# A change to a kernel

A Trainium2 kernel in Tile. Each change is traced through the code before it is run; then its result is given, and at the end why.

## The inputs

From the reference program:

~~~python
kernel_name = 'mk_macaron_d2_jaxref_r8_bc55f7'
~~~

The reference program's inputs, by name, type and shape:

~~~text
L0_attn_x: float32 [8, 512, 128]
L0_attn_Wq: float32 [1024, 128]
L0_attn_Wk: float32 [1024, 128]
L0_attn_Wv: float32 [1024, 128]
L0_attn_Wo: float32 [128, 1024]
L0_attn_bo: float32 [128]
L0_ffn_w_gate: float32 [352, 128]
L0_ffn_w_up: float32 [352, 128]
L0_ffn_w_down: float32 [128, 352]
L1_attn_w_qkv: float32 [6, 128, 384]
L1_attn_w_out: float32 [6, 128, 128]
L1_attn_b_out: float32 [6, 128]
L1_attn_gamma: float32 [6, 128]
L1_attn_beta: float32 [6, 128]
L1_ffn_Wg: float32 [8, 128]
L1_ffn_W1: float32 [8, 256, 128]
L1_ffn_W2: float32 [8, 256, 128]
L1_ffn_W3: float32 [8, 128, 256]
~~~

## The kernel

This version passes the check below.

~~~python
from contextlib import ExitStack
import concourse.bass as bass
from concourse import mybir
from concourse._compat import with_exitstack
from concourse.masks import make_identity
F32 = mybir.dt.float32
I32 = mybir.dt.int32
AF = mybir.ActivationFunctionType
ALU = mybir.AluOpType
AX = mybir.AxisListType
PSUM = bass.MemoryType.PSUM
P = 128
D = 128
NB = 8
TT = 512
NC = TT // P
GT = 4
HEADS, DH = 16, 64
NPAIR = HEADS // 2
FI = 352
FK = [(0, 128), (128, 128), (256, 96)]
BLOCK = 16
E = 8
HID = 256
DEPTH = 6
EPS = 1e-5
EXP_BITS = 0x7F800000
MAGIC = 1.5 * 2.0**22
TOWARD_ZERO = 1.0 - 2.0**-23
@with_exitstack
def macaron_kernel(
    ctx: ExitStack,
    tc,
    x_in: bass.AP,
    wqT: bass.AP,
    wkT: bass.AP,
    wvT: bass.AP,
    woT: bass.AP,
    bo: bass.AP,
    w_gate: bass.AP,
    w_up: bass.AP,
    w_down: bass.AP,
    w_qkv: bass.AP,
    w_vT: bass.AP,
    w_out: bass.AP,
    b_out: bass.AP,
    gammaT: bass.AP,
    betaT: bass.AP,
    wgT: bass.AP,
    w1T: bass.AP,
    w2T: bass.AP,
    w3T: bass.AP,
    out: bass.AP,
):
    nc = tc.nc
    const = ctx.enter_context(tc.tile_pool(name="const", bufs=1))
    stat = ctx.enter_context(tc.tile_pool(name="stat", bufs=2))
    norm = ctx.enter_context(tc.tile_pool(name="norm", bufs=3))
    route = ctx.enter_context(tc.tile_pool(name="route", bufs=2))
    misc = ctx.enter_context(tc.tile_pool(name="misc", bufs=1, space=PSUM))
    ident = const.tile([P, P], F32, name="ident")
    make_identity(nc, ident)
    eps = const.tile([P, 1], F32, name="eps")
    nc.vector.memset(eps, EPS)
    idx8 = const.tile([P, E], F32, name="idx8")
    for e in range(E):
        nc.vector.memset(idx8[:, e : e + 1], float(e - E))
    xs = []
    for t in range(NB):
        xt = const.tile([P, NC, D], F32, name=f"x{t}", tag=f"x{t}")
        xs.append(xt)
    def load_x(t):
        nc.sync.dma_start(xs[t], x_in[t].rearrange("(c p) d -> p c d", p=P))
    load_x(0)
    NW = 3 * P + 3 * P + FI
    wraw = const.tile([P, NW], F32, name="wraw")
    nc.vector.memset(wraw[:, 2 * P : 3 * P], 0.0)
    nc.vector.memset(wraw[:, 5 * P : 6 * P], 0.0)
    for i, w in enumerate((w_gate, w_up)):
        for r, (k0, kn) in enumerate(FK):
            col = (3 * i + r) * P
            nc.scalar.dma_start(wraw[:kn, col : col + P], w[k0 : k0 + kn, :])
    nc.scalar.dma_start(wraw[:, 6 * P :], w_down)
    for t in range(1, NB):
        load_x(t)
    def load(name, shape, src, engine):
        w = const.tile(shape, F32, name=name, tag=name)
        engine.dma_start(w, src)
        return w
    wq_sb = load("wq_sb", [P, HEADS * DH], wqT, nc.sync)
    wk_sb = load("wk_sb", [P, HEADS * DH], wkT, nc.sync)
    wv_sb = load("wv_sb", [P, HEADS * DH], wvT, nc.sync)
    wo_sb = load("wo_sb", [P, NPAIR, D], woT.rearrange("(k p) m -> p k m", p=P), nc.sync)
    bo_sb = load("bo_sb", [P, D], bo.partition_broadcast(P), nc.sync)
    wg_sb = load("wg_sb", [P, E], wgT, nc.sync)
    w1_sb = load("w1_sb", [P, E, HID], w1T, nc.sync)
    w2_sb = load("w2_sb", [P, E, HID], w2T, nc.sync)
    w3_sb = load(
        "w3_sb", [P, E, HID // P, D], w3T.rearrange("e (k p) d -> p e k d", p=P), nc.sync
    )
    wqkv_sb = load("wqkv_sb", [P, DEPTH, 2 * D], w_qkv[:, :, : 2 * D].rearrange("l d c -> d l c"), nc.sync)
    wvT_sb = load("wvT_sb", [P, DEPTH, D], w_vT.rearrange("l d c -> d l c"), nc.sync)
    wout_sb = load("wout_sb", [P, DEPTH, D], w_out.rearrange("l d c -> d l c"), nc.sync)
    bout_sb = load("bout_sb", [P, DEPTH, D], b_out.partition_broadcast(P), nc.sync)
    gamma_sb = load("gamma_sb", [P, DEPTH], gammaT, nc.sync)
    beta_sb = load("beta_sb", [P, DEPTH], betaT, nc.sync)
    def ln_stats(tiles):
        n = len(tiles) * NC
        st = stat.tile([P, n, 6], F32, name="st", tag="st")
        mv = stat.tile([P, n, 2], F32, name="mv", tag="mv", bufs=3)
        for i, xt in enumerate(tiles):
            for c in range(NC):
                nc.vector.bn_stats(st[:, i * NC + c, :], xt[:, c, :])
        for i in range(n):
            nc.vector.bn_aggr(mv[:, i, :], st[:, i, :])
        sd = stat.tile([P, n], F32, name="sd", tag="sd")
        nc.scalar.activation(sd, mv[:, :, 1], AF.Sqrt, bias=eps)
        rstd = stat.tile([P, n], F32, name="rstd", tag="rstd", bufs=3)
        nc.vector.reciprocal(rstd, sd)
        return mv, rstd
    def ln_apply(dst, xt, stats, i):
        mv, rstd = stats
        for c in range(NC):
            k = i * NC + c
            nc.vector.tensor_scalar(
                dst[:, c, :], xt[:, c, :], mv[:, k, 0:1], rstd[:, k : k + 1],
                ALU.subtract, ALU.mult,
            )
    def transpose4(src, name):
        ps = misc.tile([P, TT], F32, name=name, tag="misc")
        for c in range(NC):
            nc.tensor.transpose(ps[:, c * P : (c + 1) * P], src[:, c, :], ident)
        return ps
    def ln_transposed(dst, xt, stats, i):
        xh = norm.tile([P, NC, D], F32, name="xh", tag="xh")
        ln_apply(xh, xt, stats, i)
        ps = transpose4(xh, "xhT")
        nc.scalar.copy(dst, ps)
    def quantize(pool, src, tag, n):
        nb = n // BLOCK
        bc = [P, nb, BLOCK]
        def blocks(t):
            return t.rearrange("p (n k) -> p n k", k=BLOCK)
        sc = pool.tile([P, nb], F32, name=f"{tag}_sc", tag=f"{tag}_sc")
        nc.vector.tensor_reduce(sc, blocks(src), AX.X, ALU.max, apply_absolute_value=True)
        nc.vector.tensor_scalar(sc, sc, 1.0 / 6.0, 1e-12, ALU.mult, ALU.max)
        rs = pool.tile([P, nb], F32, name=f"{tag}_rs", tag=f"{tag}_rs")
        nc.vector.reciprocal(rs, sc)
        xn = pool.tile([P, n], F32, name=f"{tag}_xn", tag=f"{tag}_xn")
        nc.vector.tensor_tensor(blocks(xn), blocks(src), rs[:, :, None].to_broadcast(bc), ALU.mult)
        mg = pool.tile([P, n], F32, name=f"{tag}_mg", tag=f"{tag}_mg")
        nc.vector.tensor_scalar(
            mg.bitcast(I32), xn.bitcast(I32), EXP_BITS, None, ALU.bitwise_and
        )
        nc.vector.tensor_scalar(mg, mg, 1.0, MAGIC, ALU.max, ALU.mult)
        nc.vector.scalar_tensor_tensor(xn, xn, TOWARD_ZERO, mg, ALU.mult, ALU.add)
        nc.vector.tensor_tensor(xn, xn, mg, ALU.subtract)
        xq = pool.tile([P, n], F32, name=f"{tag}_xq", tag=f"{tag}_xq")
        nc.gpsimd.tensor_tensor(blocks(xq), blocks(xn), sc[:, :, None].to_broadcast(bc), ALU.mult)
        return xq
    wgu = const.tile([P, 2, FI], F32, name="wgu")
    wdn = const.tile([P, 3, D], F32, name="wdn")
    with tc.tile_pool(name="wq4", bufs=1) as wpool:
        wq4 = quantize(wpool, wraw, "w4", NW)
        for i in range(2):
            ps = misc.tile([P, TT], F32, name="wT", tag="misc")
            for r, (k0, kn) in enumerate(FK):
                col = (3 * i + r) * P
                nc.tensor.transpose(
                    ps[:, k0 : k0 + kn], wq4[:kn, col : col + P], ident[:kn, :kn]
                )
            nc.scalar.copy(wgu[:, i, :], ps[:, :FI])
        ps = misc.tile([P, TT], F32, name="wdT", tag="misc")
        for r, (k0, kn) in enumerate(FK):
            nc.tensor.transpose(
                ps[:kn, r * D : (r + 1) * D], wq4[:, 6 * P + k0 : 6 * P + k0 + kn], ident
            )
        nc.scalar.copy(wdn[:, 0:2, :].rearrange("p r d -> p (r d)"), ps[:, : 2 * D])
        nc.scalar.copy(wdn[:96, 2, :], ps[:96, 2 * D : 3 * D])
    def ffn4(ph):
        with tc.tile_pool(name=f"f{ph}_sb", bufs=2) as sb, tc.tile_pool(
            name=f"f{ph}_gu", bufs=2, space=PSUM
        ) as ps_gu, tc.tile_pool(name=f"f{ph}_t", bufs=3, space=PSUM) as ps_t:
            stats = {}
            def hidden(t):
                if t % GT == 0:
                    stats[t // GT] = ln_stats(xs[t : t + GT])
                xh = norm.tile([P, NC, D], F32, name="xh", tag="xh")
                ln_apply(xh, xs[t], stats[t // GT], t % GT)
                xq = quantize(sb, xh.rearrange("p c d -> p (c d)"), "x4", NC * D)
                pst = ps_t.tile([P, TT], F32, name="xqT_ps", tag="t")
                for c in range(NC):
                    nc.tensor.transpose(
                        pst[:, c * P : (c + 1) * P], xq[:, c * D : (c + 1) * D], ident
                    )
                xqT = sb.tile([P, TT], F32, name="xqT", tag="xqT")
                nc.scalar.copy(xqT, pst)
                h = sb.tile([P, NC, FI], F32, name="h", tag="h")
                for c in range(NC):
                    pg = ps_gu.tile([P, FI], F32, name="pg", tag="pg")
                    pu = ps_gu.tile([P, FI], F32, name="pu", tag="pu")
                    lhsT = xqT[:, c * P : (c + 1) * P]
                    nc.tensor.matmul(pg, lhsT, wgu[:, 0, :], start=True, stop=True)
                    nc.tensor.matmul(pu, lhsT, wgu[:, 1, :], start=True, stop=True)
                    sg = sb.tile([P, FI], F32, name="sg", tag="sg")
                    nc.scalar.activation(sg, pg, AF.Silu)
                    nc.vector.tensor_tensor(h[:, c, :], sg, pu, ALU.mult)
                return h
            def down(t, h):
                hq = quantize(sb, h.rearrange("p c f -> p (c f)"), "h4", NC * FI)
                hqT = sb.tile([P, 3, TT], F32, name="hqT", tag="hqT")
                for r, (k0, kn) in enumerate(FK):
                    pst = ps_t.tile([P, TT], F32, name="hqT_ps", tag="t")
                    for c in range(NC):
                        nc.tensor.transpose(
                            pst[:kn, c * P : (c + 1) * P],
                            hq[:, c * FI + k0 : c * FI + k0 + kn],
                            ident,
                        )
                    nc.scalar.copy(hqT[:kn, r, :], pst[:kn, :])
                py = ps_t.tile([P, NC, D], F32, name="py", tag="t")
                for c in range(NC):
                    for r, (k0, kn) in enumerate(FK):
                        nc.tensor.matmul(
                            py[:, c, :],
                            hqT[:kn, r, c * P : (c + 1) * P],
                            wdn[:kn, r, :],
                            start=(r == 0),
                            stop=(r == 2),
                        )
                nc.vector.scalar_tensor_tensor(xs[t], py, 0.5, xs[t], ALU.mult, ALU.add)
            h = hidden(0)
            for t in range(NB):
                ahead = hidden(t + 1) if t + 1 < NB else None
                down(t, h)
                h = ahead
    def attention():
        scale = DH**-0.5
        with tc.tile_pool(name="a_sb", bufs=2) as sb, tc.tile_pool(
            name="a_sc", bufs=2, space=PSUM
        ) as ps_s, tc.tile_pool(name="a_pt", bufs=2, space=PSUM) as ps_p, tc.tile_pool(
            name="a_o", bufs=1, space=PSUM
        ) as ps_o:
            stats, hTs, oTs = {}, {}, {}
            qTs, kTs, vs, pos, sums, rs = {}, {}, {}, {}, {}, {}
            probs, probsT = {}, {}
            NPT = NB * NPAIR
            def prepare(b):
                if b % GT == 0:
                    stats[b // GT] = ln_stats(xs[b : b + GT])
                hTs[b] = sb.tile([P, TT], F32, name="hT", tag="hT")
                ln_transposed(hTs[b], xs[b], stats[b // GT], b % GT)
                nc.gpsimd.tensor_tensor(
                    xs[b], xs[b], bo_sb[:, None, :].to_broadcast([P, NC, D]), ALU.add
                )
                oTs[b] = sb.tile([P, NPAIR, TT], F32, name="oT", tag="oT")
            def cols(g):
                return slice(g % NPAIR * P, (g % NPAIR + 1) * P)
            def project_q(g):
                ps = misc.tile([P, TT], F32, name="pq", tag="misc")
                nc.tensor.matmul(ps, wq_sb[:, cols(g)], hTs[g // NPAIR], start=True, stop=True)
                qTs[g] = sb.tile([P, TT], F32, name="qT", tag="qT")
                nc.scalar.mul(qTs[g], ps, scale)
            def project_k(g):
                ps = misc.tile([P, TT], F32, name="pk", tag="misc")
                nc.tensor.matmul(ps, wk_sb[:, cols(g)], hTs[g // NPAIR], start=True, stop=True)
                kTs[g] = sb.tile([P, TT], F32, name="kT", tag="kT")
                nc.scalar.copy(kTs[g], ps)
            def project_v(g):
                ps = misc.tile([P, NC, P], F32, name="pv", tag="misc")
                hT = hTs[g // NPAIR]
                for c in range(NC):
                    nc.tensor.matmul(
                        ps[:, c, :], hT[:, c * P : (c + 1) * P], wv_sb[:, cols(g)],
                        start=True, stop=True,
                    )
                vs[g] = sb.tile([P, NC, P], F32, name="v", tag="v", bufs=3)
                nc.scalar.copy(vs[g], ps)
            def scores(g, c):
                if c == 0:
                    sums[g] = sb.tile([P, NC * 2], F32, name="sums", tag="sums")
                ps = ps_s.tile([P, 2, TT], F32, name="pS", tag="pS")
                for j in range(2):
                    rows = slice(j * DH, (j + 1) * DH)
                    nc.tensor.matmul(
                        ps[:, j, :], qTs[g][rows, c * P : (c + 1) * P], kTs[g][rows, :],
                        start=True, stop=True,
                    )
                probs[g, c] = ps
            def softmax(g, c):
                ps = probs[g, c]
                nmax = sb.tile([P, 2], F32, name="nmax", tag="nmax", bufs=4)
                nc.vector.tensor_reduce(nmax, ps, AX.X, ALU.max, negate=True)
                pe = sb.tile([P, 2, TT], F32, name="pe", tag="pe", bufs=3)
                for j in range(2):
                    nc.scalar.activation(
                        pe[:, j, :], ps[:, j, :], AF.Exp, bias=nmax[:, j : j + 1],
                        accum_out=sums[g][:, 2 * c + j : 2 * c + j + 1],
                    )
                probs[g, c] = pe
            def transposes(g, c):
                half = c // 2
                if c % 2 == 0:
                    probsT[g, half] = sb.tile([P, 2, NC, 2 * P], F32, name="aT", tag="aT", bufs=4)
                pe = probs.pop((g, c))
                for j in range(2):
                    ps = ps_p.tile([P, NC, P], F32, name="pT", tag="pT")
                    for k in range(NC):
                        nc.tensor.transpose(ps[:, k, :], pe[:, j, k * P : (k + 1) * P], ident)
                    dst = probsT[g, half][:, j, :, c % 2 * P : (c % 2 + 1) * P]
                    if j == 1 and c == 3:
                        nc.scalar.copy(dst, ps)
                    else:
                        nc.vector.tensor_copy(dst, ps)
            def times_v(g, half):
                if half == 0:
                    pos[g] = ps_o.tile([P, TT], F32, name="po", tag="po")
                aT = probsT.pop((g, half))
                for k in range(NC):
                    for j in range(2):
                        rows = slice(j * DH, (j + 1) * DH)
                        nc.tensor.matmul(
                            pos[g][rows, half * 2 * P : (half + 1) * 2 * P],
                            vs[g][:, k, rows], aT[:, j, k, :],
                            start=(k == 0), stop=(k == NC - 1),
                        )
            def spread(g):
                rsum = sb.tile([P, NC * 2], F32, name="rsum", tag="rsum")
                nc.vector.tensor_scalar(rsum, sums.pop(g), 1e-10, None, ALU.add)
                nc.vector.reciprocal(rsum, rsum)
                wide = sb.tile([P, NC, P], F32, name="wide", tag="wide", bufs=1)
                nc.gpsimd.tensor_copy(
                    wide.rearrange("p c (j d) -> p (c j) d", d=DH),
                    rsum[:, :, None].to_broadcast([P, NC * 2, DH]),
                )
                ps = transpose4(wide, "pr")
                rs[g] = sb.tile([P, TT], F32, name="r", tag="r", bufs=1)
                nc.scalar.copy(rs[g], ps)
            def finish(g):
                b, pr = divmod(g, NPAIR)
                nc.vector.tensor_tensor(oTs[b][:, pr, :], pos.pop(g), rs.pop(g), ALU.mult)
            def project_out(b):
                py = misc.tile([P, NC, D], F32, name="py", tag="misc")
                for c in range(NC):
                    for k in range(NPAIR):
                        nc.tensor.matmul(
                            py[:, c, :], oTs[b][:, k, c * P : (c + 1) * P], wo_sb[:, k, :],
                            start=(k == 0), stop=(k == NPAIR - 1),
                        )
                nc.vector.tensor_tensor(xs[b], py, xs[b], ALU.add)
            prepare(0)
            project_q(0)
            project_k(0)
            project_v(0)
            pe_order = ExitStack()
            pe_order.enter_context(tc.manual_schedule(engines={mybir.EngineType.PE}))
            for g in range(NPT + 1):
                new, old, nxt = g < NPT, g > 0, g + 1 < NPT
                if new:
                    scores(g, 0)
                    scores(g, 1)
                    softmax(g, 0)
                    softmax(g, 1)
                if nxt:
                    project_q(g + 1)
                if old:
                    transposes(g - 1, 2)
                    times_v(g - 1, 0)
                    transposes(g - 1, 3)
                if nxt:
                    project_k(g + 1)
                if new:
                    scores(g, 2)
                    scores(g, 3)
                    softmax(g, 2)
                    softmax(g, 3)
                if old:
                    spread(g - 1)
                if new:
                    transposes(g, 0)
                if old:
                    times_v(g - 1, 1)
                    finish(g - 1)
                if new:
                    transposes(g, 1)
                if nxt:
                    project_v(g + 1)
                if old and g % NPAIR == 0:
                    project_out(g // NPAIR - 1)
                if g % NPAIR == NPAIR - 3 and g // NPAIR + 1 < NB:
                    prepare(g // NPAIR + 1)
            pe_order.close()
    def first_max(G, n, m, oh):
        bc = [P, n, E]
        idx = idx8[:, None, :].to_broadcast(bc)
        nc.vector.tensor_reduce(m, G, AX.X, ALU.max)
        nc.vector.tensor_tensor(oh, G, m[:, :, None].to_broadcast(bc), ALU.is_equal)
        nc.vector.tensor_tensor(oh, oh, idx, ALU.mult)
        first = route.tile([P, n], F32, name="first", tag="first")
        nc.vector.tensor_reduce(first, oh, AX.X, ALU.min)
        nc.vector.tensor_tensor(oh, idx, first[:, :, None].to_broadcast(bc), ALU.is_equal)
    def moe_route(tiles):
        n = len(tiles) * NC
        bc = [P, n, E]
        stats = ln_stats(tiles)
        hT = route.tile([P, len(tiles), TT], F32, name="mhT", tag="mhT")
        for i, xt in enumerate(tiles):
            ln_transposed(hT[:, i, :], xt, stats, i)
        pg = misc.tile([P, n, E], F32, name="pgate", tag="misc")
        for k in range(n):
            i, c = divmod(k, NC)
            nc.tensor.matmul(
                pg[:, k, :], hT[:, i, c * P : (c + 1) * P], wg_sb, start=True, stop=True
            )
        G = route.tile(bc, F32, name="G", tag="G")
        nc.vector.tensor_copy(G, pg)
        m1 = route.tile([P, n], F32, name="m1", tag="m1")
        m2 = route.tile([P, n], F32, name="m2", tag="m2")
        oh1 = route.tile(bc, F32, name="oh1", tag="oh1")
        oh2 = route.tile(bc, F32, name="oh2", tag="oh2")
        first_max(G, n, m1, oh1)
        nc.vector.scalar_tensor_tensor(G, oh1, -3.0e38, G, ALU.mult, ALU.add)
        first_max(G, n, m2, oh2)
        nc.vector.tensor_tensor(m2, m2, m1, ALU.subtract)
        nc.scalar.activation(m2, m2, AF.Exp)
        nc.vector.tensor_scalar(m1, m2, 1.0, None, ALU.add)
        nc.vector.reciprocal(m1, m1)
        nc.vector.tensor_scalar(m1, m1, 0.5, None, ALU.mult)
        nc.vector.tensor_tensor(m2, m2, m1, ALU.mult)
        w = route.tile(bc, F32, name="wexp", tag="wexp")
        nc.vector.tensor_tensor(w, oh1, m1[:, :, None].to_broadcast(bc), ALU.mult)
        nc.vector.tensor_tensor(oh2, oh2, m2[:, :, None].to_broadcast(bc), ALU.mult)
        nc.vector.tensor_tensor(w, w, oh2, ALU.add)
        return hT, w
    def moe(ph, last):
        NH = HID // P
        with tc.tile_pool(name=f"m{ph}_sb", bufs=3) as sb, tc.tile_pool(
            name=f"m{ph}_h", bufs=2, space=PSUM
        ) as ps_h, tc.tile_pool(name=f"m{ph}_y", bufs=2, space=PSUM) as ps_y:
            def hidden(rhs, e):
                gT = sb.tile([P, NH, TT], F32, name="gT", tag="gT")
                for k in range(NH):
                    cols = slice(k * P, (k + 1) * P)
                    p1 = ps_h.tile([P, TT], F32, name="p1", tag="p1")
                    nc.tensor.matmul(p1, w1_sb[:, e, cols], rhs, start=True, stop=True)
                    p2 = ps_h.tile([P, TT], F32, name="p2", tag="p2")
                    nc.tensor.matmul(p2, w2_sb[:, e, cols], rhs, start=True, stop=True)
                    s = sb.tile([P, TT], F32, name="s", tag="s")
                    nc.scalar.activation(s, p1, AF.Silu)
                    nc.vector.tensor_tensor(gT[:, k, :], s, p2, ALU.mult)
                return gT
            def combine(t, e, gT, w):
                xt = xs[t]
                py = ps_y.tile([P, NC, D], F32, name="pym", tag="pym")
                for c in range(NC):
                    for k in range(NH):
                        nc.tensor.matmul(
                            py[:, c, :], gT[:, k, c * P : (c + 1) * P], w3_sb[:, e, k, :],
                            start=(k == 0), stop=(k == NH - 1),
                        )
                for c in range(NC):
                    kc = (t % GT) * NC + c
                    nc.vector.scalar_tensor_tensor(
                        xt[:, c, :], py[:, c, :], w[:, kc, e : e + 1], xt[:, c, :],
                        ALU.mult, ALU.add,
                    )
                if last and e == E - 1:
                    nc.sync.dma_start(out[t].rearrange("(c p) d -> p c d", p=P), xt)
            behind = None
            for t in range(NB):
                if t % GT == 0:
                    hT, w = moe_route(xs[t : t + GT])
                for e in range(E):
                    hidden_done = hidden(hT[:, t % GT, :], e)
                    if behind is not None:
                        combine(*behind)
                    behind = (t, e, hidden_done, w)
            combine(*behind)
    def linear_attention():
        with tc.tile_pool(name="l_y", bufs=1) as ypool, tc.tile_pool(
            name="l_sb", bufs=6
        ) as sb, tc.tile_pool(name="l_big", bufs=5, space=PSUM) as ps_b, tc.tile_pool(
            name="l_small", bufs=2, space=PSUM
        ) as ps_m:
            def layer(l, batches, ys):
                wq_l = wqkv_sb[:, l, 0:D]
                wk_l = wqkv_sb[:, l, D : 2 * D]
                stats = ln_stats([ys[b] for b in batches])
                hTs, eqs, rqs, eks, rks, ms = [], [], [], [], [], []
                for i, b in enumerate(batches):
                    y = ys[b]
                    xh = norm.tile([P, NC, D], F32, name="xh", tag="xh")
                    ln_apply(xh, y, stats, i)
                    ph = ps_b.tile([P, TT], F32, name="ph", tag="big")
                    for c in range(NC):
                        nc.tensor.transpose(ph[:, c * P : (c + 1) * P], xh[:, c, :], ident)
                    hT = sb.tile([P, TT], F32, name="lhT", tag="hT")
                    nc.scalar.activation(
                        hT, ph, AF.Identity,
                        scale=gamma_sb[:, l : l + 1], bias=beta_sb[:, l : l + 1],
                    )
                    hTs.append(hT)
                    nc.gpsimd.tensor_tensor(
                        y, y, bout_sb[:, l, None, :].to_broadcast([P, NC, D]), ALU.add
                    )
                for hT in hTs:
                    pq = ps_b.tile([P, TT], F32, name="lpq", tag="big")
                    nc.tensor.matmul(pq, wq_l, hT, start=True, stop=True)
                    nmq = sb.tile([P, 1], F32, name="nmq", tag="nmq")
                    nc.vector.tensor_reduce(nmq, pq, AX.X, ALU.max, negate=True)
                    eq = sb.tile([P, TT], F32, name="eq", tag="eq")
                    sq = sb.tile([P, 1], F32, name="sq", tag="sq")
                    nc.scalar.activation(eq, pq, AF.Exp, bias=nmq, accum_out=sq)
                    rq = sb.tile([P, 1], F32, name="rq", tag="rq")
                    nc.vector.reciprocal(rq, sq)
                    eqs.append(eq)
                    rqs.append(rq)
                    pk = ps_b.tile([P, NC, D], F32, name="lpk", tag="big")
                    for c in range(NC):
                        nc.tensor.matmul(
                            pk[:, c, :], hT[:, c * P : (c + 1) * P], wk_l, start=True, stop=True
                        )
                    nmk = sb.tile([P, NC], F32, name="nmk", tag="nmk")
                    nc.vector.tensor_reduce(nmk, pk, AX.X, ALU.max, negate=True)
                    ek = sb.tile([P, NC, D], F32, name="ek", tag="ek")
                    sk = sb.tile([P, NC], F32, name="sk", tag="sk")
                    for c in range(NC):
                        nc.scalar.activation(
                            ek[:, c, :], pk[:, c, :], AF.Exp, bias=nmk[:, c : c + 1],
                            accum_out=sk[:, c : c + 1],
                        )
                    rk = sb.tile([P, NC], F32, name="rk", tag="rk")
                    nc.vector.reciprocal(rk, sk)
                    eks.append(ek)
                    rks.append(rk)
                for i in range(len(batches)):
                    pqt = ps_b.tile([P, NC, D], F32, name="pqt", tag="big")
                    for c in range(NC):
                        nc.tensor.transpose(pqt[:, c, :], eqs[i][:, c * P : (c + 1) * P], ident)
                    eqt = sb.tile([P, NC, D], F32, name="eqt", tag="eqt")
                    nc.vector.tensor_tensor(
                        eqt, pqt, rks[i][:, :, None].to_broadcast([P, NC, D]), ALU.mult
                    )
                    eqs[i] = eqt
                for i in range(len(batches)):
                    pm = ps_m.tile([P, D], F32, name="pm", tag="small")
                    for c in range(NC):
                        nc.tensor.matmul(
                            pm, eqs[i][:, c, :], eks[i][:, c, :], start=(c == 0), stop=(c == NC - 1)
                        )
                    mT = sb.tile([P, D], F32, name="mT", tag="mT")
                    nc.vector.tensor_scalar(mT, pm, rqs[i], None, ALU.mult)
                    ms.append(mT)
                for i in range(len(batches)):
                    pm = ps_m.tile([P, D], F32, name="pm2", tag="small")
                    nc.tensor.matmul(pm, ms[i], wout_sb[:, l, :], start=True, stop=True)
                    ms[i] = sb.tile([P, D], F32, name="lm2", tag="m2")
                    nc.scalar.copy(ms[i], pm)
                for i in range(len(batches)):
                    pm = ps_m.tile([P, D], F32, name="pm3", tag="small")
                    nc.tensor.matmul(pm, wvT_sb[:, l, :], ms[i], start=True, stop=True)
                    ms[i] = sb.tile([P, D], F32, name="lm3", tag="m3")
                    nc.scalar.copy(ms[i], pm)
                for i, b in enumerate(batches):
                    po = ps_b.tile([P, NC, D], F32, name="lpo", tag="big")
                    for c in range(NC):
                        nc.tensor.matmul(
                            po[:, c, :], hTs[i][:, c * P : (c + 1) * P], ms[i], start=True, stop=True
                        )
                    nc.vector.tensor_tensor(ys[b], po, ys[b], ALU.add)
                    if l == DEPTH - 1:
                        nc.gpsimd.tensor_tensor(xs[b], xs[b], ys[b], ALU.add)
            ys = []
            for b in range(NB):
                if b % GT == 0:
                    stats = ln_stats(xs[b : b + GT])
                y = ypool.tile([P, NC, D], F32, name=f"y{b}", tag=f"y{b}")
                ln_apply(y, xs[b], stats, b % GT)
                ys.append(y)
            for l in range(DEPTH):
                for g in range(NB // GT):
                    layer(l, list(range(g * GT, (g + 1) * GT)), ys)
    ffn4(0)
    attention()
    ffn4(1)
    moe(0, last=False)
    linear_attention()
    moe(1, last=True)
def _layouts(inputs):
    import numpy as np
    a = {k: np.asarray(v) for k, v in inputs.items()}
    return {
        "x": a["L0_attn_x"],
        "wqT": a["L0_attn_Wq"].T,
        "wkT": a["L0_attn_Wk"].T,
        "wvT": a["L0_attn_Wv"].T,
        "woT": a["L0_attn_Wo"].T,
        "bo": a["L0_attn_bo"],
        "w_gate": a["L0_ffn_w_gate"],
        "w_up": a["L0_ffn_w_up"],
        "w_down": a["L0_ffn_w_down"],
        "w_qkv": a["L1_attn_w_qkv"],
        "w_vT": a["L1_attn_w_qkv"][:, :, 2 * D :].transpose(0, 2, 1),
        "w_out": a["L1_attn_w_out"],
        "b_out": a["L1_attn_b_out"],
        "gammaT": a["L1_attn_gamma"].T,
        "betaT": a["L1_attn_beta"].T,
        "wgT": a["L1_ffn_Wg"].T,
        "w1T": a["L1_ffn_W1"].transpose(2, 0, 1),
        "w2T": a["L1_ffn_W2"].transpose(2, 0, 1),
        "w3T": a["L1_ffn_W3"].transpose(0, 2, 1),
    }
def kernel(**inputs):
    import numpy as np
    import concourse.bacc as bacc
    import concourse.tile as tile
    from concourse.bass_utils import run_bass_kernel_spmd
    nc = bacc.Bacc("TRN2", target_bir_lowering=False, num_devices=1)
    arrays, args = {}, []
    for name, v in _layouts(inputs).items():
        v = np.ascontiguousarray(v)
        arrays[f"in_{name}"] = v
        args.append(
            nc.dram_tensor(f"in_{name}", v.shape, mybir.dt.from_np(v.dtype), kind="ExternalInput").ap()
        )
    args.append(nc.dram_tensor("out_0", (NB, TT, D), F32, kind="ExternalOutput").ap())
    with tile.TileContext(nc) as tc:
        macaron_kernel(tc, *args)
    r = run_bass_kernel_spmd(nc, [arrays], core_ids=[0])
    return r.results[0]["out_0"]
~~~

## The check

Each version is built for the chip and then run in the instruction-level simulator with its race detector on. The run must end, and the outputs must be finite and agree with the reference within bounds. A version can fail by a data race, a semaphore race, a deadlock, NaN or inf, wrong values, a read of memory that it has not written, or a refusal by the build. The simulator fills memory that was never written with NaN and refuses most reads of bytes that still belong to an earlier tile. Tile gives a tile its slot at its first write; tiles of one tag take their slots in the order in which the code first writes them, while other ready work may be reordered; a deadlock over slots is found when the kernel is built.

## Change 1, to the kernel above

~~~diff
--- before.py
+++ after.py
@@ -56,7 +56,7 @@
     const = ctx.enter_context(tc.tile_pool(name="const", bufs=1))
     stat = ctx.enter_context(tc.tile_pool(name="stat", bufs=2))
     norm = ctx.enter_context(tc.tile_pool(name="norm", bufs=3))
-    route = ctx.enter_context(tc.tile_pool(name="route", bufs=2))
+    dram = ctx.enter_context(tc.tile_pool(name="dram", bufs=1, space=bass.MemoryType.DRAM))
     misc = ctx.enter_context(tc.tile_pool(name="misc", bufs=1, space=PSUM))
     ident = const.tile([P, P], F32, name="ident")
     make_identity(nc, ident)
@@ -65,6 +65,16 @@
     idx8 = const.tile([P, E], F32, name="idx8")
     for e in range(E):
         nc.vector.memset(idx8[:, e : e + 1], float(e - E))
+    ones = const.tile([P, P], F32, name="ones")
+    nc.vector.memset(ones, 1.0)
+    before = const.tile([P, P], F32, name="before")
+    nc.gpsimd.affine_select(
+        before, ones, pattern=[[1, P]], compare_op=ALU.is_gt, fill=0.0, base=0,
+        channel_multiplier=-1,
+    )
+    slot_no = const.tile([1, 40], F32, name="slot_no")
+    for s in range(40):
+        nc.vector.memset(slot_no[:, s : s + 1], float(s))
     xs = []
     for t in range(NB):
         xt = const.tile([P, NC, D], F32, name=f"x{t}", tag=f"x{t}")
@@ -93,11 +103,15 @@
     wo_sb = load("wo_sb", [P, NPAIR, D], woT.rearrange("(k p) m -> p k m", p=P), nc.sync)
     bo_sb = load("bo_sb", [P, D], bo.partition_broadcast(P), nc.sync)
     wg_sb = load("wg_sb", [P, E], wgT, nc.sync)
-    w1_sb = load("w1_sb", [P, E, HID], w1T, nc.sync)
-    w2_sb = load("w2_sb", [P, E, HID], w2T, nc.sync)
-    w3_sb = load(
-        "w3_sb", [P, E, HID // P, D], w3T.rearrange("e (k p) d -> p e k d", p=P), nc.sync
-    )
+    wall = const.tile([P, E * 3 * HID], F32, name="wall")
+    wall_e = wall.rearrange("p (e h) -> p e h", h=3 * HID)
+    nc.sync.dma_start(wall_e[:, :, :HID], w1T)
+    nc.sync.dma_start(wall_e[:, :, HID : 2 * HID], w2T)
+    for k in range(HID // P):
+        nc.sync.dma_start(
+            wall_e[:, :, 2 * HID + k * D : 2 * HID + (k + 1) * D],
+            w3T.rearrange("e (k p) d -> p k e d", p=P)[:, k],
+        )
     wqkv_sb = load("wqkv_sb", [P, DEPTH, 2 * D], w_qkv[:, :, : 2 * D].rearrange("l d c -> d l c"), nc.sync)
     wvT_sb = load("wvT_sb", [P, DEPTH, D], w_vT.rearrange("l d c -> d l c"), nc.sync)
     wout_sb = load("wout_sb", [P, DEPTH, D], w_out.rearrange("l d c -> d l c"), nc.sync)
@@ -390,7 +404,23 @@
                 if g % NPAIR == NPAIR - 3 and g // NPAIR + 1 < NB:
                     prepare(g // NPAIR + 1)
             pe_order.close()
-    def first_max(G, n, m, oh):
+    MG = 4
+    NN = MG * NC
+    NS = 2 * NN + E - 1
+    QS = 4
+    NQ = (NS + QS - 1) // QS
+    EW = 3 * HID
+    zeros = const.tile([P, D], F32, name="zeros")
+    nc.vector.memset(zeros, 0.0)
+    scratch = []
+    for i in range(NB // MG):
+        xg = dram.tile([NQ * QS * P, D], F32, name=f"xg{i}")
+        yg = dram.tile([NQ * QS * P, D], F32, name=f"yg{i}")
+        nc.sync.dma_start(
+            xg.rearrange("(s p) d -> p s d", p=P), zeros[:, None, :].to_broadcast([P, NQ * QS, D])
+        )
+        scratch.append((xg, yg))
+    def first_max(route, G, n, m, oh):
         bc = [P, n, E]
         idx = idx8[:, None, :].to_broadcast(bc)
         nc.vector.tensor_reduce(m, G, AX.X, ALU.max)
@@ -399,13 +429,16 @@
         first = route.tile([P, n], F32, name="first", tag="first")
         nc.vector.tensor_reduce(first, oh, AX.X, ALU.min)
         nc.vector.tensor_tensor(oh, idx, first[:, :, None].to_broadcast(bc), ALU.is_equal)
-    def moe_route(tiles):
-        n = len(tiles) * NC
+    def moe_route(route, tiles, xg):
+        n = NN
         bc = [P, n, E]
         stats = ln_stats(tiles)
-        hT = route.tile([P, len(tiles), TT], F32, name="mhT", tag="mhT")
+        xh = route.tile([P, n, D], F32, name="mxh", tag="mxh")
+        hT = route.tile([P, len(tiles), TT], F32, name="mhT", tag="mhT", bufs=1)
         for i, xt in enumerate(tiles):
-            ln_transposed(hT[:, i, :], xt, stats, i)
+            xhi = xh[:, i * NC : (i + 1) * NC, :]
+            ln_apply(xhi, xt, stats, i)
+            nc.scalar.copy(hT[:, i, :], transpose4(xhi, "xhT"))
         pg = misc.tile([P, n, E], F32, name="pgate", tag="misc")
         for k in range(n):
             i, c = divmod(k, NC)
@@ -418,64 +451,163 @@
         m2 = route.tile([P, n], F32, name="m2", tag="m2")
         oh1 = route.tile(bc, F32, name="oh1", tag="oh1")
         oh2 = route.tile(bc, F32, name="oh2", tag="oh2")
-        first_max(G, n, m1, oh1)
+        first_max(route, G, n, m1, oh1)
         nc.vector.scalar_tensor_tensor(G, oh1, -3.0e38, G, ALU.mult, ALU.add)
-        first_max(G, n, m2, oh2)
+        first_max(route, G, n, m2, oh2)
+        both = route.tile(bc, F32, name="both", tag="both")
+        nc.vector.tensor_tensor(both, oh1, oh2, ALU.add)
+        both_f = both.rearrange("p n e -> p (n e)")
+        pk = misc.tile([P, 2, n, E], F32, name="prank", tag="misc")
+        nc.tensor.matmul(
+            pk[:, 0].rearrange("p n e -> p (n e)"), before, both_f, start=True, stop=True
+        )
+        nc.tensor.matmul(
+            pk[:, 1].rearrange("p n e -> p (n e)"), ones, both_f, start=True, stop=True
+        )
+        base = [route.tile([P, n + 1, E], F32, name=f"base{i}", tag=f"base{i}") for i in range(2)]
+        nc.vector.memset(base[0][:, 0, :], 0.0)
+        nc.vector.memset(base[1][:, 0, :], 0.0)
+        nc.vector.tensor_copy(base[0][:, 1:, :], pk[:, 1])
+        step = 1
+        while step < n:
+            src, dst = base
+            nc.vector.tensor_tensor(
+                dst[:, 1 + step :, :], src[:, 1 + step :, :], src[:, 1 : n + 1 - step, :], ALU.add
+            )
+            nc.vector.tensor_copy(dst[:, 1 : 1 + step, :], src[:, 1 : 1 + step, :])
+            base = base[::-1]
+            step *= 2
+        base = base[0]
+        slots = route.tile([P, E], F32, name="slots", tag="slots")
+        nc.vector.tensor_scalar(slots, base[:, n, :], 1.0 / P, 0.5 - 0.5 / P, ALU.mult, ALU.add)
+        nc.vector.tensor_scalar(slots, slots, 2.0**23, None, ALU.add)
+        nc.vector.tensor_scalar(slots, slots, -(2.0**23), None, ALU.add)
+        ends = [route.tile([P, E], F32, name=f"end{i}", tag=f"end{i}") for i in range(2)]
+        nc.vector.tensor_copy(ends[0], slots)
+        for step in (1, 2, 4):
+            src, dst = ends
+            nc.vector.tensor_tensor(dst[:, step:], src[:, step:], src[:, : E - step], ALU.add)
+            nc.vector.tensor_copy(dst[:, :step], src[:, :step])
+            ends = ends[::-1]
+        end = ends[0]
+        le = route.tile([1, NQ * QS, E - 1], F32, name="le", tag="le")
+        nc.vector.tensor_tensor(
+            le, end[0:1, None, : E - 1].to_broadcast([1, NQ * QS, E - 1]),
+            slot_no[:, :, None].to_broadcast([1, NQ * QS, E - 1]), ALU.is_le,
+        )
+        of = route.tile([1, NQ * QS], F32, name="of", tag="of")
+        nc.vector.tensor_reduce(of, le, AX.X, ALU.add)
+        nc.vector.tensor_scalar(of, of, float(EW), None, ALU.mult)
+        table = route.tile([1, NQ * QS], I32, name="table", tag="table")
+        nc.vector.tensor_copy(table, of)
+        nc.vector.tensor_tensor(slots, end, slots, ALU.subtract)
+        nc.vector.tensor_scalar(slots, slots, float(P), None, ALU.mult)
+        row = route.tile(bc, F32, name="row", tag="row")
+        nc.vector.tensor_tensor(row, pk[:, 0], base[:, :n, :], ALU.add)
+        nc.vector.tensor_tensor(row, row, slots[:, None, :].to_broadcast(bc), ALU.add)
+        rows = []
+        for j, oh in enumerate((oh1, oh2)):
+            nc.vector.tensor_tensor(oh, oh, row, ALU.mult)
+            rf = route.tile([P, n], F32, name="rf", tag=f"rf{j}")
+            nc.vector.tensor_reduce(rf, oh, AX.X, ALU.add)
+            ri = route.tile([P, n], I32, name="ri", tag=f"ri{j}")
+            nc.vector.tensor_copy(ri, rf)
+            rows.append(ri)
+        for k in range(n):
+            for ri in rows:
+                nc.gpsimd.indirect_dma_start(
+                    xg[:, :], bass.IndirectOffsetOnAxis(ap=ri[:, k : k + 1], axis=0),
+                    xh[:, k, :], None,
+                )
         nc.vector.tensor_tensor(m2, m2, m1, ALU.subtract)
         nc.scalar.activation(m2, m2, AF.Exp)
         nc.vector.tensor_scalar(m1, m2, 1.0, None, ALU.add)
         nc.vector.reciprocal(m1, m1)
         nc.vector.tensor_scalar(m1, m1, 0.5, None, ALU.mult)
         nc.vector.tensor_tensor(m2, m2, m1, ALU.mult)
-        w = route.tile(bc, F32, name="wexp", tag="wexp")
-        nc.vector.tensor_tensor(w, oh1, m1[:, :, None].to_broadcast(bc), ALU.mult)
-        nc.vector.tensor_tensor(oh2, oh2, m2[:, :, None].to_broadcast(bc), ALU.mult)
-        nc.vector.tensor_tensor(w, w, oh2, ALU.add)
-        return hT, w
+        return rows, (m1, m2), table
     def moe(ph, last):
         NH = HID // P
-        with tc.tile_pool(name=f"m{ph}_sb", bufs=3) as sb, tc.tile_pool(
-            name=f"m{ph}_h", bufs=2, space=PSUM
-        ) as ps_h, tc.tile_pool(name=f"m{ph}_y", bufs=2, space=PSUM) as ps_y:
-            def hidden(rhs, e):
-                gT = sb.tile([P, NH, TT], F32, name="gT", tag="gT")
-                for k in range(NH):
-                    cols = slice(k * P, (k + 1) * P)
-                    p1 = ps_h.tile([P, TT], F32, name="p1", tag="p1")
-                    nc.tensor.matmul(p1, w1_sb[:, e, cols], rhs, start=True, stop=True)
-                    p2 = ps_h.tile([P, TT], F32, name="p2", tag="p2")
-                    nc.tensor.matmul(p2, w2_sb[:, e, cols], rhs, start=True, stop=True)
-                    s = sb.tile([P, TT], F32, name="s", tag="s")
-                    nc.scalar.activation(s, p1, AF.Silu)
-                    nc.vector.tensor_tensor(gT[:, k, :], s, p2, ALU.mult)
-                return gT
-            def combine(t, e, gT, w):
-                xt = xs[t]
-                py = ps_y.tile([P, NC, D], F32, name="pym", tag="pym")
-                for c in range(NC):
-                    for k in range(NH):
+        with tc.tile_pool(name=f"m{ph}_r", bufs=2) as route, tc.tile_pool(
+            name=f"m{ph}_sb", bufs=3
+        ) as sb, tc.tile_pool(
+            name=f"m{ph}_h", bufs=3, space=PSUM
+        ) as ps_h, tc.tile_pool(name=f"m{ph}_t", bufs=2, space=PSUM) as ps_t, tc.tile_pool(
+            name=f"m{ph}_y", bufs=2, space=PSUM
+        ) as ps_y:
+            def experts(xg, yg, table):
+                for q in range(NQ):
+                    x = sb.tile([P, QS, D], F32, name="xgs", tag="xgs")
+                    nc.sync.dma_start(
+                        x, xg[q * QS * P : (q + 1) * QS * P, :].rearrange("(s p) d -> p s d", p=P)
+                    )
+                    pt = ps_t.tile([P, QS, P], F32, name="xgT_ps", tag="t")
+                    for s in range(QS):
+                        nc.tensor.transpose(pt[:, s, :], x[:, s, :], ident)
+                    xT = sb.tile([P, QS, P], F32, name="xgT", tag="xgT")
+                    nc.scalar.copy(xT, pt)
+                    ats = []
+                    g = sb.tile([P, QS, HID], F32, name="g", tag="g")
+                    for s in range(QS):
+                        k = q * QS + s
+                        at = nc.tensor.value_load(
+                            table[0:1, k : k + 1], min_val=0, max_val=(E - 1) * EW
+                        )
+                        ats.append(at)
+                        ph = ps_h.tile([P, 2, HID], F32, name="ph", tag="h")
                         nc.tensor.matmul(
-                            py[:, c, :], gT[:, k, c * P : (c + 1) * P], w3_sb[:, e, k, :],
-                            start=(k == 0), stop=(k == NH - 1),
-                        )
-                for c in range(NC):
-                    kc = (t % GT) * NC + c
-                    nc.vector.scalar_tensor_tensor(
-                        xt[:, c, :], py[:, c, :], w[:, kc, e : e + 1], xt[:, c, :],
-                        ALU.mult, ALU.add,
-                    )
-                if last and e == E - 1:
-                    nc.sync.dma_start(out[t].rearrange("(c p) d -> p c d", p=P), xt)
-            behind = None
-            for t in range(NB):
-                if t % GT == 0:
-                    hT, w = moe_route(xs[t : t + GT])
-                for e in range(E):
-                    hidden_done = hidden(hT[:, t % GT, :], e)
-                    if behind is not None:
-                        combine(*behind)
-                    behind = (t, e, hidden_done, w)
-            combine(*behind)
+                            ph.rearrange("p a h -> p (a h)"), xT[:, s, :],
+                            wall[:, bass.ds(at, 2 * HID)], start=True, stop=True,
+                        )
+                        nc.scalar.activation(g[:, s, :], ph[:, 0, :], AF.Silu)
+                        nc.vector.tensor_tensor(g[:, s, :], g[:, s, :], ph[:, 1, :], ALU.mult)
+                    gT = sb.tile([P, QS, NH, P], F32, name="gT", tag="gT")
+                    for s2 in range(0, QS, 2):
+                        pt = ps_t.tile([P, 2, NH, P], F32, name="gT_ps", tag="t")
+                        for s in range(2):
+                            for k in range(NH):
+                                nc.tensor.transpose(
+                                    pt[:, s, k, :], g[:, s2 + s, k * P : (k + 1) * P], ident
+                                )
+                        nc.vector.tensor_copy(gT[:, s2 : s2 + 2], pt)
+                    py = ps_y.tile([P, QS, D], F32, name="pym", tag="y")
+                    for s in range(QS):
+                        for k in range(NH):
+                            nc.tensor.matmul(
+                                py[:, s, :], gT[:, s, k, :],
+                                wall[:, bass.ds(ats[s] + (2 * HID + k * D), D)],
+                                start=(k == 0), stop=(k == NH - 1),
+                            )
+                    y = sb.tile([P, QS, D], F32, name="ygs", tag="ygs")
+                    nc.scalar.copy(y, py)
+                    nc.sync.dma_start(
+                        yg[q * QS * P : (q + 1) * QS * P, :].rearrange("(s p) d -> p s d", p=P), y
+                    )
+            def combine(tiles, t0, yg, rows, ws):
+                for i, xt in enumerate(tiles):
+                    for c in range(NC):
+                        k = i * NC + c
+                        for ri, w in zip(rows, ws):
+                            yk = sb.tile([P, D], F32, name="yk", tag="yk", bufs=8)
+                            nc.gpsimd.indirect_dma_start(
+                                yk, None, yg[:, :],
+                                bass.IndirectOffsetOnAxis(ap=ri[:, k : k + 1], axis=0),
+                            )
+                            nc.vector.scalar_tensor_tensor(
+                                xt[:, c, :], yk, w[:, k : k + 1], xt[:, c, :], ALU.mult, ALU.add
+                            )
+                    if last:
+                        nc.sync.dma_start(out[t0 + i].rearrange("(c p) d -> p c d", p=P), xt)
+            pe_order = ExitStack()
+            pe_order.enter_context(tc.manual_schedule(engines={mybir.EngineType.PE}))
+            groups = []
+            for t in range(0, NB, MG):
+                xg, yg = scratch[t // MG]
+                groups.append((t, xs[t : t + MG], xg, yg, *moe_route(route, xs[t : t + MG], xg)))
+            for t, tiles, xg, yg, rows, ws, table in groups:
+                experts(xg, yg, table)
+                combine(tiles, t, yg, rows, ws)
+            pe_order.close()
     def linear_attention():
         with tc.tile_pool(name="l_y", bufs=1) as ypool, tc.tile_pool(
             name="l_sb", bufs=6
~~~

### Trace

**1. The diff, hunk by hunk.**
- Pools: the outer `route` goes and a DRAM pool `dram` (bufs=1) arrives.
- Constants: `ones`, `before` [128,128] and `slot_no` [1,40].
- Weights: `w1_sb`, `w2_sb`, `w3_sb` become one `wall` [128, 6144].
- Sizes and scratch: MG=4, NN=16, NS=39, QS=4, NQ=10, EW=768; `zeros`; DRAM tiles `xg{i}`, `yg{i}` of [5120,128].
- `first_max` takes `route`.
- `moe_route`: keeps `mxh`, computes ranks in `prank`, prefix sums in `base0/1` and `end0/1`, `table`, row indices `ri0/1`, then scatters to `xg`.
- `moe`: PSUM pools h×3, t×2, y×2; `experts` with register-addressed weights; `combine` with gathers; PE under `manual_schedule`.

**2. `before`.** The pattern `[[1, P]]` with `channel_multiplier=-1` and `is_gt` gives j − p > 0, so `before[p, j]` is 1 for j > p and 0 otherwise. `ones` is memset first. As stationary operand, out[j] = sum over p < j of `both[p]`, the exclusive rank inside a token tile. The `ones` matmul gives the tile total on every partition. Entries are 0 or 1 and sums are at most 128, so fp32 is exact.

**3. `wall`.** Expert e has columns e·768 to e·768+767: W1 at 0, W2 at 256, W3 at 512 + k·128. The view `p k e d` indexed by `[:, k]` is [128, 8, 128], matching the destination slice [128, 8, 128]. The two loads of k=0 and k=1 cover 512 to 767. Every byte is written. The largest read is at 5376 + 640 with 128 columns, ending at 6144, exactly the width.

**4. PSUM space.** The one bank of `misc`, plus 3, 2 and 2, makes 8. `ph` is 2·256 fp32 = 2 KiB; `xgT_ps` 4·128, `gT_ps` 2·2·128, `pym` 4·128, all one bank. `prank` is 256 fp32. It fits exactly. SBUF in this phase: about 85 KiB of constants, about 6 KiB of `norm`, about 36 KiB of `route` and 46 KiB of `sb`, well under 208 KiB. Attention loses the old `route` space and gains under 2 KiB.

**5. Two start matmuls in one bank.** The halves of `prank` are each a single start/stop matmul on disjoint columns. The Trainium skill (PSUM) states that `first_mm` clears bits and not data, so the first half keeps its values. In `pym`, each group of k=0,1 completes before the next s starts, so no open group loses its bits.

**6. Prefix over 16 tiles.** `base[0][:, 1:]` holds the totals; index 0 is zero in both tiles. At step=1, dst[2:17] = src[2:17] + src[1:16] and dst[1:2] is copied. Step=4: dst[5:17] = src[5:17] + src[1:13]. Step=8: dst[9:17] with src[1:9]. Widths match, and source and destination are different tiles. Four swaps end in `base[0]`, with index n the grand total. All of indices 0..16 are written.

**7. Slot counts.** `slots` = c/128 + 0.5 − 1/256. For c=0 this is 0.496, to 0; for c=1 it is 0.5039, to 1; for c=128 it is 1.496, to 1; for c=129, 1.5039, to 2. Adding 2^23 rounds to an integer and subtracting it returns that integer, in separate instructions. The sum of ceilings for 4096 assignments over 8 experts is at most floor((4096 + 8·127)/128) = 39, below the 40 slots available. Does a row exceed 5119? The last used is 39·128 − 1 = 4991. It does not.

**8. Ends and table.** Steps 1, 2, 4 make an inclusive prefix over 8 experts; the loop assigns `ends[::-1]` three times and takes `ends[0]`, the last destination. `le` counts ends[0..6] ≤ slot, giving 0..7, so even unused slots name expert 7. The table is at most 5376, within `max_val`. `slot_no` is written in all 40 columns. Both inputs of `le` start in partition 0, so no quadrant mismatch arises.

**9. Row indices.** `row` = rank in tile + base of earlier tiles + 128·(end − slots). One input is in PSUM and one in SBUF, which VectorE may take. `tensor_reduce` of `oh*row` picks one value, exact below 2^24, and the copy to int32 is exact. `oh1` and `oh2` are distinct experts after −3e38 is added to the winner, so rows are distinct within and across scatters; the warning on repeated indices in one scatter does not apply.

**10. Contents of `xg`.** Are padding rows unwritten? The zero DMA writes [128,40,128], all 5120 rows, before the scatters. In the second `moe` padding rows hold old finite values; their results land in `yg` rows that no `ri` names. All 10 quads write `yg` before `combine` gathers. The transposes, `Silu` and matmuls see finite data.

**11. DRAM order.** The scatters go on GpSimd's queue and the loads of `xg` on SP's. The Trainium skill (DMA) says two DMAs through the same engine are not ordered, so completion waits are needed. `xg` and `yg` are pool tiles and Tile tracks their accesses; each scatter names `xg[:, :]` and each gather `yg[:, :]`, so overlap is with the whole tile. The same tracking covers phase 1's scatters against phase 0's reads. This closes.

**12. DRAM tags.** `xg` and `yg` in the loop have `name=f"xg{i}"` and no tag, with bufs=1. Would `xg0` and `xg1` share a slot? If the tag were the Python variable name, they would share one tag. If the tag comes from the given name, they are separate. The printed code does not decide this; the default name is drawn from the variable, and an explicit name most naturally replaces it. It stays a risk.

**13. Lifetimes in `route`.** Both groups are routed before any experts. `ri0`, `ri1`, `m1`, `m2`, `table`, `mxh` have bufs=2 and two allocations per phase, so nothing waits on a later reader. `mhT` has bufs=1, last read by group 0's gate matmuls, which come earlier in PE order than group 1's transposes. `prank` is released by `row` before group 1 needs `misc`.

**14. Experts under fixed PE order.** Quad 0: `xgT_ps`, four `ph`, two `gT_ps`, `pym`. The fourth `ph` needs the first one's readers, ACT and DVE, which need only `ph` and `g`. The second `gT_ps` takes the slot of `xgT_ps`, read by the ACT copy already. Quad 5 and quad 9 repeat this. No wait points forward. `gT` is fully written by s2=0 and 2.

**15. Register addressing.** `value_load` on PE reads `table[0:1, k:k+1]`, int32, after its copy. Four values live through the quad, reused by `ats[s] + (512 + k·128)`. A few registers per quad; the allocator reuses them. The moving operand is 512 columns at most, in SBUF, in range (step 3).

**16. Combine and weights.** `m1` becomes 0.5/(1+exp(d)), `m2` becomes exp(d) times that, matching `rows` order. Both multiply the gathered expert outputs and add to `xt`, the old sum with the zero-weight experts left out. `yk` has 8 buffers, each read by one DVE instruction. The output DMA follows the last c of each tile.

**17. Weighing.** Arithmetic, coverage, banks and ordering close. The riskiest new access is the scatter into `xg` followed by the SP load, closed by the tracking of the whole `xg[:, :]` tile. The leftover doubts are the default tag in step 12 and builder acceptance of register-addressed PE operands. The forecast is a pass.

Verdict before the run: it passes the check (chance of passing: 77 in 100).

### Result

The version passed the check.

## Why change 1 passed

A near version produced NaN or inf:

~~~text
NonfiniteError: xg_10717 has 16256 nan elements, 24.8046875%
~~~

From that version to this one:

~~~diff
--- before.py
+++ after.py
@@ -57,4 +57,5 @@
     stat = ctx.enter_context(tc.tile_pool(name="stat", bufs=2))
     norm = ctx.enter_context(tc.tile_pool(name="norm", bufs=3))
+    dram = ctx.enter_context(tc.tile_pool(name="dram", bufs=1, space=bass.MemoryType.DRAM))
     misc = ctx.enter_context(tc.tile_pool(name="misc", bufs=1, space=PSUM))
     ident = const.tile([P, P], F32, name="ident")
@@ -410,4 +411,14 @@
     NQ = (NS + QS - 1) // QS
     EW = 3 * HID
+    zeros = const.tile([P, D], F32, name="zeros")
+    nc.vector.memset(zeros, 0.0)
+    scratch = []
+    for i in range(NB // MG):
+        xg = dram.tile([NQ * QS * P, D], F32, name=f"xg{i}")
+        yg = dram.tile([NQ * QS * P, D], F32, name=f"yg{i}")
+        nc.sync.dma_start(
+            xg.rearrange("(s p) d -> p s d", p=P), zeros[:, None, :].to_broadcast([P, NQ * QS, D])
+        )
+        scratch.append((xg, yg))
     def first_max(route, G, n, m, oh):
         bc = [P, n, E]
@@ -524,5 +535,5 @@
         ) as ps_h, tc.tile_pool(name=f"m{ph}_t", bufs=2, space=PSUM) as ps_t, tc.tile_pool(
             name=f"m{ph}_y", bufs=2, space=PSUM
-        ) as ps_y, tc.tile_pool(name=f"m{ph}_d", bufs=2, space=bass.MemoryType.DRAM) as dram:
+        ) as ps_y:
             def experts(xg, yg, table):
                 for q in range(NQ):
@@ -592,6 +603,5 @@
             groups = []
             for t in range(0, NB, MG):
-                xg = dram.tile([NQ * QS * P, D], F32, name="xg", tag="xg")
-                yg = dram.tile([NQ * QS * P, D], F32, name="yg", tag="yg")
+                xg, yg = scratch[t // MG]
                 groups.append((t, xs[t : t + MG], xg, yg, *moe_route(route, xs[t : t + MG], xg)))
             for t, tiles, xg, yg, rows, ws, table in groups:
~~~

The place most likely to break is padding. Each expert's rows are rounded up to whole slots of 128 rows. `indirect_dma_start` writes only the rows named in `ri`, yet `experts` loads every row of all NQ·QS = 40 slots.

The line that keeps this right is the fill of `xg` from `zeros[:, None, :].to_broadcast([P, NQ * QS, D])`. It covers 40·128 = 5120 rows before any scatter.

The near version allocated `xg` inside `moe` from pool `m{ph}_d` and never filled it. Its message gives 16256 = 127·128 NaN elements, and 16256 / 0.248046875 = 65536 = 512·128. That is one quad load of 512 rows with 127 unwritten, likely the `nc.sync.dma_start` of `x`. The rule comes from the check: memory never written is filled with NaN.

`scratch` is made once, outside `moe`, so the second `moe` finds old finite rows in the padding. No `ri` names the `yg` rows computed from padding, so `combine` never gathers them.

What the chip would hold in unfilled rows was not run.

The trace in hindsight. The forecast was right. Step 10 decided it: it asked whether padding rows are unwritten and closed on the zero DMA over all 5120 rows, which is the very fault of the near version. Step 7's bound supports it: floor((4096 + 1016)/128) = 39 slots, last row 4991. Step 12 rested on a guess about the default tag; the pass shows that `xg0` and `xg1` caused no slot deadlock. Step 15 guessed at register reuse and acceptance of register-addressed PE operands; the build accepted them. Step 11 leaned on Tile's dependency tracking, and the race detector reported nothing. Step 17 ranked the scatter-to-load order as riskiest, though the near version broke on the padding that step 10 had closed.

To carry over. When a change scatters rows into a padded DRAM buffer and then loads whole blocks of it, count the rows the scatter names against the rows the load reads. Find the write that covers the difference before the first load.
